# A change to a kernel

A Trainium2 kernel in raw Bass. Each change is traced through the code before it is run; then its result is given, and at the end why.

## The inputs

The reference program's inputs, by name, type and shape:

~~~text
L0_attn_x: float32 [4, 512, 256]
L0_attn_Wx: float32 [512, 256]
L0_attn_Wz: float32 [512, 256]
L0_attn_WB: float32 [8192, 256]
L0_attn_WC: float32 [8192, 256]
L0_attn_Wdt: float32 [64, 256]
L0_attn_Wlam: float32 [64, 256]
L0_attn_Wth: float32 [4096, 256]
L0_attn_A_log: float32 [64]
L0_attn_Bn_w: float32 [128]
L0_attn_Cn_w: float32 [128]
L0_attn_B_bias: float32 [64, 128]
L0_attn_C_bias: float32 [64, 128]
L0_attn_Wout: float32 [256, 512]
L0_ffn_Wr: float32 [64, 256]
L0_ffn_Wg: float32 [64, 256, 96]
L0_ffn_Wu: float32 [64, 256, 96]
L0_ffn_Wd: float32 [64, 96, 256]
~~~

## The kernel

This version passes the check below. Parts that the changes do not touch are left out, as marked.

~~~python
from contextlib import ExitStack, nullcontext
import numpy as np
import concourse.bass as bass
from concourse import mybir
F32 = mybir.dt.float32
F32R = mybir.dt.float32r
I32, U32 = mybir.dt.int32, mybir.dt.uint32
ALU = mybir.AluOpType
ACT = mybir.ActivationFunctionType
AX_X = mybir.AxisListType.X
P = 128
BATCH, SEQ, D = 4, 512, 256
# ... lines 13 to 15 left out
TT = SEQ // P
# ... lines 17 to 26 left out
NH, HP, NS = 64, 8, 128
NP = NH // 2
CL = 64
NC = SEQ // CL
DIN = NH * HP
KI = DIN // P
# ... lines 33 to 41 left out
class Signal:
    def __init__(self, every, ctx, nc, name, ahead=0, unit=1):
        self.sem, self.first, self.unit = ctx.enter_context(nc.semaphore(name)), 1 + ahead, unit
        every.append(self)
    def at(self, n):
        return n * self.unit + self.first
def split_matmul(e, dst, pairs, start, stop):
    n, c, ins = len(pairs) * 3, 0, None
    for (ah, al), (mh, ml) in pairs:
        for a, m in ((ah, mh), (al, mh), (ah, ml)):
            ins = e.matmul(dst, a, m, start=start and c == 0, stop=stop and c == n - 1,
                           skip_group_check=not (start and stop))
            c += 1
    return ins
def build(nc, x_in, w_gu, w_down, w_router, w_att, w_x, w_z, w_dtl, w_dth, a_log, w_out, bias_in, norm_w_in,
          rank_in, ident_in, cst_in, out):
    with ExitStack() as ctx:
# ... lines 59 to 68 left out
        bank = [psum(f"bank{i}", [P, SEQ])[:, :] for i in range(4)]
        cs_sn = psum("cs_sn", [P, 2, SEQ])
        bank += [cs_sn[:, i, :] for i in range(2)] + [psum(f"bank{i}", [P, SEQ])[:, :] for i in (6, 7)]
        sb = sb_in(ctx)
        xs = sb("xs", [P, BATCH, KD, SEQ])
        xn = sb("xn", [P, KD, SEQ + 2])
        xh, xl = sb("xh", [P, KD, SEQ], F32R), sb("xl", [P, KD, SEQ], F32R)
        xc, sq = sb("xc", [P, KD, SEQ]), sb("sq", [P, KD, SEQ])
        std, rstd = sb("std", [P, TT]), sb("rstd", [P, TT])
        eps_ln, eps_nm, magic, half_pi = (sb(n, [P, 1]) for n in ("eps_ln", "eps_nm", "magic", "half_pi"))
        mean_w = sb("mean_w", [P, P])
        ident = sb("ident", [P, P])
        wr_sb = sb("wr_sb", [P, KD, NE])
        CST = {}
        at_col = 0
        for n, w in (("shift_mask", SEQ), ("diag_mask", CL), ("last_row", 1), ("head_mask", 4),
                     ("chunk_mask", 2), ("one_hot", 62)):
            CST[n] = (at_col, w)
            at_col += w
        cst = sb("cst", [P, at_col])
        constant = lambda n: cst[:, CST[n][0]:CST[n][0] + CST[n][1]]
        one_hot = constant("one_hot")
        before, every = sb("before", [P, P], F32R), sb("every", [P, P], F32R)
        col = sb("col", [P, 2])
        idx = sb("idx", [P, NH2 * RT * TOPK], U32)
        w8 = sb("w8", [P, NH2 * RT, TOPK])
        owner = sb("owner", [1, NRB], I32)
        need = sb("need", [1, NE // 4 + NH2], I32)
        rest0 = sb("rest0", [P, NE])
        full0, own0 = sb("full0", [P, 1]), sb("own0", [P, 1])
        keep = sb("keep", [P, RT, D])
        ic = [sb(f"ic{i}", [P, 1], U32) for i in range(2)]
        with ExitStack() as ffn_ctx:
            sb = sb_in(ffn_ctx)
            wgu = sb("wgu", [P, NE, KD, NI2])
            std1, rstd1 = sb("std1", [P, TT]), sb("rstd1", [P, TT])
            lmax, wsum, wrec = sb("lmax", [P, RT]), sb("wsum", [P, RT]), sb("wrec", [P, RT])
            top, slot8 = sb("top", [P, RT, TOPK]), sb("slot8", [P, RT, TOPK])
            nblk, cumb, base, past, delta, limit, part_of = (
                sb(n, [P, NE]) for n in ("nblk", "cumb", "base", "past", "delta", "limit", "part_of"))
            needf = sb("needf", [1, NE // 4])
            last_group = sb("last_group", [1, 1])
            ecol = sb("ecol", [P, 1])
            xt = [keep, sb("xt1", [P, RT, D])]
            rank_raw = xt[1][:, :, :].rearrange("p t d -> p (t d)")[:, 0:2 * P + 2]
            xg = [xh[:, :, :].bitcast(F32).rearrange("p k (b d) -> p (k b) d", d=D), xl[:, :, :].bitcast(F32).rearrange("p k (b d) -> p (k b) d", d=D),
                  sb("xg2", [P, 4, D])]
            slot, nth, fourth = (sb(n, [P, RT * TOPK]) for n in ("slot", "nth", "fourth"))
            wd = [sb(f"wd{i}", [NI, D]) for i in range(NWD)]
            xgT = [sb(f"xgT{i}", [P, KD, P]) for i in range(3)]
            sg, hh = ([sb(f"{n}{i}", [P, NI]) for i in range(2)] for n in ("sg", "hh"))
            hT = [sb(f"hT{i}", [NI, P]) for i in range(2)]
            ys = [sb(f"ys{i}", [P, 4, D]) for i in range(NYS)]
            with ExitStack() as route_ctx:
                sb = sb_in(route_ctx)
                xn1, xc1, sq1 = (sb(n, [P, KD, SEQ]) for n in ("xn1", "xc1", "sq1"))
                lg, ex, rest = (sb(n, [P, RT, NE]) for n in ("lg", "ex", "rest"))
                comb = rest
                chosen = sb("chosen", [P, RT, NE], F32R)
            rows_of = lambda a: [a[:, i, j * D:(j + 1) * D] for i in range(KD) for j in range(SEQ // D)]
            flat = lambda a: a[:, :, :].rearrange("p t n -> p (t n)")
            yk = [[a[:, k, :] for k in range(TOPK)] for a in xt] + [
                rows_of(xc) + rows_of(sq), rows_of(xc1) + rows_of(sq1)]
            acc = rows_of(xn1) + [flat(a)[:, i * D:(i + 1) * D] for a in (lg, ex) for i in range(2)]
        xd, yd = (nc.dram_tensor(n, [SLOTS, D], F32, kind="Internal").ap() for n in ("xd", "yd"))
        watt_dram = nc.dram_tensor("watt_dram", [NP, P, 2, ATW], F32R, kind="Internal").ap().bitcast(F32)
        attn_ctx = ctx
        sb = sb_in(attn_ctx)
        xbc = [sb(f"xbc{i}", [P, 4, SEQ]) for i in range(4)]
# ... lines 138 to 144 stand in the diff
        x1p = [sb(f"x1p{i}", [P, P]) for i in range(4)]
        xwp = [sb(f"xwp{i}", [P, P]) for i in range(2)]
        st_in = bank[7][:, 0:ENDW]
        st = sb("st", [P, 32 * NC])
        ysb = sb("ysb", [P, TT, DIN])
        decay_t = sb("decay_t", [P, NC, NP, 2])
        dt_bc, al_bc = ([sb(f"{n}{i}", [P, SEQ]) for i in range(2)] for n in ("dt_bc", "al_bc"))
        end_bc = [sb(f"end_bc{i}", [P, ENDW]) for i in range(4)]
        rr_bc = [sb(f"rr_bc{i}", [P, 4, SEQ]) for i in range(2)]
        wb, th = ([sb(f"{n}{i}", [P, 2, w], F32R) for i in range(2)] for n, w in (("wb", BCW), ("th", THW)))
        wb_raw, th_raw = keep[:, 0:4, :].rearrange("p t d -> p (t d)"), sb("th_raw", [P, D])
        acc4, ykq = keep[:, 4:8, :], sb("ykq", [P, D])
        stage = [ykq, th_raw]
        wx_sb = xbc[3][:, 0:KD, :]
        wz_sb = xbc[0][:, 0:KD, :]
        wo_sb = xbc[0][:, KD:, :].rearrange("p a b -> p (a b)").rearrange("p (f m) -> p f m", f=KI)
        wdtl_sb = xbc[2][:, 0, 0:KD * 2 * NH].rearrange("p (k n) -> p k n", k=KD)
        wdth_sb = xbc[2][:, 1, 0:KD * NH].rearrange("p (k n) -> p k n", k=KD)
# ... lines 163 to 170 stand in the diff
        cinv = sq[:, 0, 0:TT * NH].rearrange("p (t n) -> p t n", t=TT)
        one, cum = sb("one", [P, 1]), sb("cum", [P, SEQ])
        ones = one[:, :].to_broadcast([P, SEQ])
        ytmp = cum[0:CL, 0:SEQ // 2]
        afr = ths
        dth = rot[0][0:NH, 0, :]
        alpha = rot[0][0:NH, 1, :]
        alpha0 = rot[0][0:NH, 2, :]
        dect = rot[0][0:NH, 3, :]
        hrow = rot[1][0:NH, 0:3, :].rearrange("p a b -> p (a b)")[:, 0:ROWW]
        dtk = tmp[:, 0, :].rearrange("p (s t n) -> p s t n", s=2, t=TT)
        lamk = tmp[:, 1, :].rearrange("p (s t n) -> p s t n", s=2, t=TT)
        gam = tmp[:, 2, 0:TT * NH].rearrange("p (t n) -> p t n", t=TT)
# ... lines 184 to 190 stand in the diff
        a_const, a_x = arr("a_const"), arr("a_x")
        a_wgu, a_out = arr("a_wgu"), arr("a_out")
        a_yz = arr("a_yz")
        a_zf, a_sc = [arr(f"a_zf{i}") for i in range(NH2)], soft("a_sc")
        a_sp = [soft(f"a_sp{i}") for i in range(2)]
        a_xg, a_wd, a_ys = ([arr(f"{n}{i}") for i in range(c)] for n, c in (("a_xg", NXG), ("a_wd", NWD), ("a_ys", NYS)))
        a_yk = [soft(f"a_yk{i}") for i in range(2 * RING)]
        e_init, e_phase = ev("e_init"), ev("e_phase")
        e_mean, e_xc, e_sq, e_var, e_std, e_rstd, e_xn, e_xh, e_xl = (
            ev(n) for n in "e_mean e_xc e_sq e_var e_std e_rstd e_xn e_xh e_xl".split())
        e_lg, e_sub, e_ex, e_chain, e_mask, e_rank, e_tc, e_row = (
            ev(n) for n in "e_lg e_sub e_ex e_chain e_mask e_rank e_tc e_row".split())
        e_idx, e_owner, e_w8, e_xtT, e_xt = (ev(n) for n in "e_idx e_owner e_w8 e_xtT e_xt".split())
        e_xgT, e_xe, e_gu, e_sl, e_hh, e_hTm, e_hT, e_dn, e_ys = (
            ev(n) for n in "e_xgT e_xe e_gu e_sl e_hh e_hTm e_hT e_dn e_ys".split())
        e_cm, e_aT = ev("e_cm"), ev("e_aT")
        e_xo = ev("e_xo")
        def unread(e, dst, n):
            for _ in range(n):
                e.matmul(dst.rearrange("p (t n) -> p t n", n=P), before[:, :], every[:, :].unsqueeze(1).to_broadcast([P, TT, P]), start=True, stop=True)
        def end_phase(e, n, turning=0):
            e.drain().then_inc(e_phase.sem, 1)
            unread(e, bank[2][:, :], turning)
            e.wait_ge(e_phase.sem, e_phase.at(5 * (n + 1)))
            e.nop(nofuse=True)
        def stream(s):
            if isinstance(s, int):
                return lambda k: xs[:, s, k, :]
            return lambda k: xs[:, bass.ds(s, 1), k, :].rearrange("p a t -> p (a t)")
        e_rb = ev("e_rb")
        LN_TILES = [(xc, sq, xn, xh, xl, std, rstd, bank[2], bank[3]),
                    (xc1, sq1, xn1, None, None, std1, rstd1, bank[4], bank[5])]
        def layernorm_pe(e, r, streams, turning=False):
            runs = [(r + i, x) + LN_TILES[i] for i, x in enumerate(streams)]
            for r, x, xc, sq, xn, h, l, std, rstd, mb, vb in runs:
                for k in range(KD):
                    ins = e.matmul(mb[:, :], mean_w[:, :], x(k), start=k == 0, stop=k == KD - 1)
                ins.then_inc(e_mean.sem, 1)
            for r, x, xc, sq, xn, h, l, std, rstd, mb, vb in runs:
                unread(e, bank[6][:, :], 10 if turning else 0)
                e.wait_ge(e_sq.sem, e_sq.at(r + 1))
                for t in range(TT):
                    for k in range(KD):
                        ins = e.matmul(vb[:, t:t + 1], sq[:, k, t * P:(t + 1) * P], mean_w[:, 0:1], start=k == 0, stop=k == KD - 1)
                ins.then_inc(e_var.sem, 1)
            for r, x, xc, sq, xn, h, l, std, rstd, mb, vb in runs:
                unread(e, bank[6][:, :], 1 if turning else 0)
                e.wait_ge(e_rstd.sem, e_rstd.at(r + 1))
                for t in range(TT):
                    ins = e.matmul(mb[:, t * P:(t + 1) * P], rstd[:, t:t + 1].to_broadcast([P, P]), ident[:, :], start=True, stop=True)
                ins.then_inc(e_rb.sem, 1)
        def layernorm_dve(e, r, streams, b=None):
            runs = [(r + i, x) + LN_TILES[i] for i, x in enumerate(streams)]
            for r, x, xc, sq, xn, h, l, std, rstd, mb, vb in runs:
                e.wait_ge(e_mean.sem, e_mean.at(r + 1))
                for k in range(KD):
                    ins = e.tensor_tensor(xc[:, k, :], x(k), mb[:, :], ALU.subtract)
                ins.then_inc(e_xc.sem, 1)
            for r, x, xc, sq, xn, h, l, std, rstd, mb, vb in runs:
                e.wait_ge(e_std.sem, e_std.at(r + 1))
                e.reciprocal(rstd[:, :], std[:, :]).then_inc(e_rstd.sem, 1)
            for r, x, xc, sq, xn, h, l, std, rstd, mb, vb in runs:
                e.wait_ge(e_rb.sem, e_rb.at(r + 1))
                for k in range(KD):
                    e.tensor_tensor(xn[:, k, 0:SEQ], xc[:, k, :], mb[:, :], ALU.mult).then_inc(e_xn.sem, 1)
            for r, x, xc, sq, xn, h, l, std, rstd, mb, vb in runs if b is not None else ():
                for k in range(KD):
                    e.wait_ge(e_xh.sem, e_xh.at(KD * b + k + 1))
                    e.tensor_tensor(l[:, k, :], xn[:, k, 0:SEQ], h[:, k, :].bitcast(F32), ALU.subtract).then_inc(e_xl.sem, 1)
        def layernorm_act(e, r, streams, b=None):
            runs = [(r + i, x) + LN_TILES[i] for i, x in enumerate(streams)]
            for r, x, xc, sq, xn, h, l, std, rstd, mb, vb in runs:
                e.wait_ge(e_xc.sem, e_xc.at(r + 1))
                e.activation(sq[:, :, :], xc[:, :, :], ACT.Square).then_inc(e_sq.sem, 1)
            for r, x, xc, sq, xn, h, l, std, rstd, mb, vb in runs:
                e.wait_ge(e_var.sem, e_var.at(r + 1))
                e.activation(std[:, :], vb[:, 0:TT], ACT.Sqrt, bias=eps_ln[:, 0:1]).then_inc(e_std.sem, 1)
# ... lines 268 to 277 left out
        per_half = lambda a, h, n: a[:, h * n:h * n + n] if isinstance(h, int) else a[:, bass.ds(h * n, n)]
        def route_pe(e, g, h, r):
# ... lines 280 to 298 left out
            e.matmul(rkb[:, :], before[:, :], chosen[:, :, :].rearrange("p t n -> p (t n)"), start=True, stop=False, skip_group_check=True)
            for t in range(RT - 1):
                n = RT - 1 - t
                e.matmul(rkb[:, (t + 1) * NE:].rearrange("p (t n) -> p t n", n=NE), every[:, :],
                         chosen[:, t, :].unsqueeze(1).to_broadcast([P, n, NE]), start=False, stop=t == RT - 2, skip_group_check=True)
# ... lines 304 to 484 left out
        def token_dve(e, g, t):
            u, s, c = GI[g] * RT + t, (g % NH2) * SG + t // TT, slice(t % TT * P, t % TT * P + P)
# ... lines 487 to 493 left out
        def blocks_pe(e, c):
# ... lines 495 to 509 left out
            def gate_up(n, v):
# ... lines 511 to 513 left out
                for k in range(KD):
                    w = wgu[:, v, k, :] if isinstance(v, int) else wgu[:, bass.ds(v, 1), k, :].rearrange("p a c -> p (a c)")
# ... lines 516 to 603 left out
        def blocks_sp(e, c):
# ... lines 605 to 622 left out
            def load_down(n, v):
                if B + n >= NWD:
                    e.wait_ge(e_dn.sem, e_dn.at(B + n - NWD + 1))
                e.dma_start(wd[(B + n) % NWD][:, :], w_down[v] if isinstance(v, int) else w_down[bass.ds(v, 1), :, :].rearrange("a i d -> (a i) d")).then_inc(a_wd[(B + n) % NWD].sem, 16)
# ... lines 627 to 688 left out
        def ffn_sp(e, c):
            for i in range(4):
                n = slice(i * NE // 4, (i + 1) * NE // 4)
# ... lines 692 to 699 left out
        gathers = lambda b: isinstance(b, int)
        def index_pool(e, n, q, j, first):
            c = bass.ds(first + q, 1) if not isinstance(first + q, int) else slice(first + q, first + q + 1)
# ... lines 703 to 710 left out
        def gather_turn_dve(e, b, n, q, it, j):
            tile = bass.ds(it >> 1, 1) if not isinstance(it, int) else slice(it >> 1, (it >> 1) + 1)
            w = w8[:, :, :].rearrange("p t k -> p (t k)")
            c = RT * TOPK + b * NP + q
            w = w[:, c:c + 1] if isinstance(c, int) else w[:, bass.ds(c, 1)]
# ... lines 716 to 744 left out
        def zero_fill_sp(e, h, w):
            n = NE // 4
            for first in ((0, NE) if h == 0 else (NRB,)):
                rows = xd[first * P:(first + NE) * P, :].rearrange("(p b) d -> p (b d)", p=P)
# ... lines 749 to 751 left out
        a_r1, a_r2, a_roww = arr("a_r1"), arr("a_r2"), arr("a_roww")
# ... lines 753 to 759 left out
        is_first = lambda b: isinstance(b, int) and b == 0
        pair_of = lambda a, q: a[q] if isinstance(q, int) else a[bass.ds(q, 1)].rearrange(
# ... lines 762 to 766 left out
        e_G, e_M, e_bte, e_bt = ev("e_G"), ev("e_M", 1), ev("e_bte"), ev("e_bt", 4)
        e_S, e_H, e_Y, e_yev = ev("e_S", 1), ev("e_H", 2), ev("e_Y", 3), ev("e_yev")
        e_pj, e_X, e_ssm, e_sr = ev("e_pj", 4), ev("e_X", 2), ev("e_ssm", 1), ev("e_sr")
# ... lines 770 to 773 left out
        SSB, YB = bank[2], bank[3]
# ... lines 775 to 779 left out
        def prep_pe(e, b, r):
# ... lines 781 to 794 left out
            first = None if is_first(b) else (b - 1) * (NP // 2) + 1
            A_pe(e, b * NP, 0, first, [0, 1, 2])
            unread(e, bank[2][:, :], 16)
            A_pe(e, b * NP, 0, first, [3])
            A_pe(e, b * NP + 1, 1, first, [0, 1])
            ss_pe(e, b * NP, 0)
            A_pe(e, b * NP + 1, 1, first, [2, 3])
# ... lines 802 to 804 left out
            for k in range(NC):
                ins = e.matmul(W[2][CL:P, k * CL:(k + 1) * CL], dect[:, k * CL:(k + 1) * CL], ident[0:NH, 0:NH],
# ... lines 807 to 812 left out
            T_pe(e, b * NP, 0, first)
# ... lines 814 to 816 left out
        def prep_act(e, b):
# ... lines 818 to 830 left out
            e.activation(hm(sp_e), hm(sp_e), ACT.Exp, scale=-1.0)
            e.activation(tm(sp_e), tm(sp_e), ACT.Exp, scale=-1.0).then_inc(e_pc.sem, 1)
# ... lines 833 to 835 left out
            e.activation(neg_a[:, :], neg_a[:, :], ACT.Copy, scale=-1.0).then_inc(e_pc.sem, 1)
# ... lines 837 to 842 left out
            e.activation(alpha, dth, ACT.Exp, scale=neg_a[:, 0:1]).then_inc(e_pc.sem, 1)
# ... lines 844 to 847 left out
            src = W[2][CL:P, :].rearrange("p (k a q) -> p k q a", k=NC, a=2)
            e.activation(decay_t[CL:P, :, :, :], src, ACT.Copy).then_inc(e_p3.sem, 1)
# ... lines 850 to 858 left out
        def prep_dve(e, b):
# ... lines 860 to 894 left out
            ends = dect.rearrange("p (k c) -> p k c", k=NC)[:, 1:NC - 1, CL - 1]
# ... lines 896 to 916 left out
            e.memset(YB[CL:P, 0:2 * PW], 0.0).then_inc(e_z0.sem, 1)
# ... lines 918 to 964 left out
        def attn_load_sp(e, b):
            wb_load_sp(e, b, 0, 0)
            th_load_sp(e, b, 0, 0)
            for dst, src in ((wx_sb, w_x), (wdtl_sb, w_dtl), (wdth_sb, w_dth),
                             (bias, bias_in), (norm_w, norm_w_in), (neg_a, a_log)):
# ... lines 970 to 987 left out
        def prep_sp(e, b):
            e.wait_ge(e_p4.sem, e_p4.at(b + 1))
            e.nop(nofuse=True)
            for a in range(2):
                r = slice(a * NP, (a + 1) * NP)
# ... lines 993 to 995 left out
                    dst = row_dram[:, kp, SEQ + a * (SEQ // 2):SEQ + (a + 1) * (SEQ // 2)]
                    s4 = hrow[r, SEQ:2 * SEQ].rearrange("p (t k c) -> p t k c", t=TT, k=2)
                    e.dma_start(dst.rearrange("q (t c) -> q t c", t=TT), s4[:, :, kp, :]).then_inc(a_roww.sem, 16)
            R_sp1(e, b * (NP // 2))
            e.wait_ge(a_roww.sem, a_roww.at(8 * (b + 1)))
            e.nop(nofuse=True)
            dt_sp(e, 0, 0)
            al_sp(e, 0, 0)
            R_sp2(e, b * (NP // 2), 0)
            dt_sp(e, 1, 1)
            R_sp3(e, b * (NP // 2), 0)
            end_sp(e, 0, 0)
            al_sp(e, 1, 1)
            end_sp(e, 1, 1)
        def row_sp(e, dst, q, cols, sem):
            for a in range(2):
                src = row_dram[q] if isinstance(q, int) else row_dram[bass.ds(q, 1)].rearrange("a r w -> (a r) w")
                half = slice(CL * a, CL * a + CL)
                e.dma_start(dst[half, :], src[a:a + 1, cols].to_broadcast([CL, cols.stop - cols.start])).then_inc(sem, 16)
        def dt_sp(e, q, j):
            row_sp(e, dt_bc[j % 2], q, slice(0, SEQ), a_dt[j % 2].sem)
        def al_sp(e, q, j):
            row_sp(e, al_bc[j % 2], q, slice(SEQ, 2 * SEQ), a_al[j % 2].sem)
        def end_sp(e, q, j):
            row_sp(e, end_bc[j % 4], q, slice(2 * SEQ, ROWW), a_end[j % 4].sem)
        def T_pe(e, m, j, cnt):
            if cnt is None:
                e.wait_ge(e_ths.sem, e_ths.at(m + 1))
            else:
                e.wait_ge(a_th[j % 2].sem, a_th[j % 2].at(cnt))
            e.wait_ge(e_nfr.sem, e_nfr.at(m))
            split_matmul(e, W[2][:, :], [(pair_w(th[j % 2], 0, k), xpair[k]) for k in range(KD)], True, True).then_inc(e_th.sem, 1)
        def T_dve1(e, m, j, cnt):
            e.wait_ge(e_th.sem, e_th.at(m + 1))
            e.wait_ge(a_dt[j % 2].sem, a_dt[j % 2].at(2 * cnt))
            e.scalar_tensor_tensor(W[2][:, :], W[2][:, :], float(1 / (2 * np.pi)), dt_bc[j % 2][:, :], ALU.mult, ALU.mult).then_inc(e_tu.sem, 1)
            e.wait_ge(e_tu.sem, e_tu.at(m + 1))
            e.wait_ge(e_nfr.sem, e_nfr.at(m))
            e.tensor_tensor_scan(cum[:, :], ones, W[2][:, :], 0.0, ALU.mult, ALU.add).then_inc(e_cum.sem, 1)
        def T_dve2(e, m, j):
            e.wait_ge(e_rnd.sem, e_rnd.at(m + 1))
            e.wait_ge(e_cs.sem, e_cs.at(m))
            e.wait_ge(e_cum.sem, e_cum.at(m + 1))
            e.scalar_tensor_tensor(nfr[:, :], W[2][:, :], MAGIC, cum[:, :], ALU.subtract, ALU.subtract).then_inc(e_nfr.sem, 1)
        def T_act2(e, m, j):
            e.wait_ge(e_cum.sem, e_cum.at(m + 1))
            e.wait_ge(e_nfr.sem, e_nfr.at(m))
            e.activation(W[2][:, :], cum[:, :], ACT.Identity, bias=magic[:, 0:1]).then_inc(e_rnd.sem, 1)
        def T_act3(e, m, j):
            e.wait_ge(e_nfr.sem, e_nfr.at(m + 1))
            e.activation(afr[:, :], nfr[:, :], ACT.Abs).then_inc(e_afr.sem, 1)
            e.wait_ge(e_t.sem, e_t.at(2 * m))
            e.activation(cs_sn[:, 1, :], nfr[:, :], ACT.Sin, scale=-TWO_PI)
            e.wait_ge(e_afr.sem, e_afr.at(m + 1))
            e.activation(cs_sn[:, 0, :], afr[:, :], ACT.Sin, scale=-TWO_PI, bias=half_pi[:, 0:1]).then_inc(e_cs.sem, 1)
        by_turns = lambda i: XBANK[i % 2]
        behind_transposes = lambda i: XBANK[i % 2]
        def A_pe(e, m, j, cnt, parts=range(4), of=by_turns):
            if parts[0] == 0 and cnt is None:
                e.wait_ge(e_wbs.sem, e_wbs.at(m + 1))
            elif parts[0] == 0:
                e.wait_ge(a_wb[j % 2].sem, a_wb[j % 2].at(cnt))
            for i in parts:
                if of is by_turns:
                    e.wait_ge(e_X.sem, e_X.at(4 * m + i - 1))
                elif i < 2:
                    e.wait_ge(e_bt.sem, e_bt.at(2 * (m - 4) + 1 + i))
                else:
# ... lines 1064 to 1078 stand in the diff
                e.wait_ge(e_t.sem, e_t.at(2 * (m - 3)))
# ... lines 1080 to 1093 stand in the diff
        def R_sp1(e, gm):
            e.wait_ge(e_sr.sem, e_sr.at(gm + 1))
# ... lines 1096 to 1102 stand in the diff
            e.dma_start(rr_dram[par].rearrange("r (c w) -> (r c) w", w=32), rc[:, :]).then_inc(a_r2.sem, 16)
        def R_sp3(e, gm, par):
            e.wait_ge(a_r2.sem, a_r2.at(gm + 1))
            e.nop(nofuse=True)
            e.wait_ge(e_xcc.sem, e_xcc.at(2 * (gm - 1)))
            e.nop(nofuse=True)
            for a in range(2):
                src = rr_dram[par].rearrange("(g a) t -> a g t", a=2)[a:a + 1]
                e.dma_start(rr_bc[par][CL * a:CL * a + CL, :, :], src.to_broadcast([CL, 4, SEQ])).then_inc(a_rr[par].sem, 16)
        def F_dve1(e, n, j, cnt):
            e.wait_ge(e_X.sem, e_X.at(4 * (n + 1)))
            par = (j // 2) % 2
            if j % 2 == 0:
                e.wait_ge(a_rr[par].sem, a_rr[par].at(2 * cnt))
            for ty, dst in ((0, e_xb), (1, e_xcc)):
                r = rr_bc[par][:, 2 * ty + j % 2, :]
                both = xbc[j][:, 2 * ty:2 * ty + 2, :]
                e.tensor_tensor(both, both, r.unsqueeze(1).to_broadcast([P, 2, SEQ]), ALU.mult).then_inc(dst.sem, 1)
        def F_dve2(e, n, j, cnt):
            p2, dk = j % 2, dks[j % 2]
            e.wait_ge(a_al[j % 2].sem, a_al[j % 2].at(2 * cnt))
            e.wait_ge(e_M.sem, e_M.at(n - 1))
            e.tensor_tensor_scan(dk, constant("shift_mask"), al_bc[j % 2][:, :], 0.0, ALU.add, ALU.mult).then_inc(e_D.sem, 1)
            e.wait_ge(e_D.sem, e_D.at(n + 1))
            e.wait_ge(e_xp.sem, e_xp.at(n + 1))
            e.wait_ge(e_S.sem, e_S.at(n - 1))
            dend = dk.rearrange("p (c w) -> p c w", w=CL)[:, :, CL - 1:CL].to_broadcast([P, 2 * TT, PW])
            e.scalar_tensor_tensor(xwp[p2][:, :].rearrange("p (c w) -> p c w", w=PW), dend, constant("last_row"),
                                             x1p[j][:, :].rearrange("p (c w) -> p c w", w=PW), ALU.add, ALU.mult).then_inc(e_xw.sem, 1)
        def F_dve3(e, n, j, q, types):
            if types[0] == 0:
                e.wait_ge(e_xcc.sem, e_xcc.at(n + 1))
                e.wait_ge(e_cs.sem, e_cs.at(n + 1))
                e.wait_ge(e_Y.sem, e_Y.at(n - 1))
                e.wait_ge(e_R.sem, e_R.at(n))
            X, R = xbc[j], rot[j % 2]
            for ty in types:
                bias_of = lambda i: bias[:, bass.ds(q, 1) if not isinstance(q, int) else slice(q, q + 1), i:i + 1].rearrange("p a c -> p (a c)")
                for o, i in ((R, 2 * ty), (tmp, 2 * ty + 1)):
                    ins = e.scalar_tensor_tensor(o[:, 2 * ty:2 * ty + 2, :], X[:, i, :].unsqueeze(1).to_broadcast([P, 2, SEQ]),
                                                 bias_of(i), cs_sn[:, :, :], ALU.add, ALU.mult)
                ins.then_inc(e_t.sem, 1)
        def F_pool(e, n, j, types):
            R = rot[j % 2]
            for ty in types:
                e.wait_ge(e_t.sem, e_t.at(2 * n + ty + 1))
                e.tensor_tensor(R[:, 2 * ty, :], R[:, 2 * ty, :], tmp[:, 2 * ty + 1, :], ALU.subtract)
                ins = e.tensor_tensor(R[:, 2 * ty + 1, :], R[:, 2 * ty + 1, :], tmp[:, 2 * ty, :], ALU.add)
            if ty == 1:
                ins.then_inc(e_R.sem, 1)
        e_own, e_Dp = ev("e_own"), ev("e_Dp")
        def own_pool(e, n, q):
            blocks = lambda a: a.rearrange("p (c w) -> p c w", w=CL)
            r = rho[:, bass.ds(2 * q, 2) if not isinstance(q, int) else slice(2 * q, 2 * q + 2), :].rearrange("p a t -> p (a t)")
            e.wait_ge(e_Dp.sem, e_Dp.at(n))
            e.nop(nofuse=True)
            e.tensor_tensor(blocks(own), constant("diag_mask").unsqueeze(1).to_broadcast([P, 2 * TT, CL]), r.unsqueeze(2).to_broadcast([P, 2 * TT, CL]), ALU.mult).then_inc(e_own.sem, 1)
        def D_pool(e, n, j):
            e.wait_ge(e_own.sem, e_own.at(n + 1))
            e.wait_ge(e_xw.sem, e_xw.at(n + 1))
            e.tensor_tensor(dks[j % 2], dks[j % 2], own, ALU.add).then_inc(e_Dp.sem, 1)
        def XP_act(e, n, j, q):
            e.wait_ge(e_Y.sem, e_Y.at(n - 3))
            for dst, src in ((x1p, x1),):
                v = src[:, bass.ds(2 * q, 2) if not isinstance(q, int) else slice(2 * q, 2 * q + 2), :, :]
                for k in range(2):
                    o = dst[j % 4][:, :].rearrange("p (c k d) -> p c k d", c=2 * TT, k=2)[:, :, k, :]
                    in_chunk = constant("chunk_mask")[:, k:k + 1]
                    ins = e.activation(o, v.rearrange("p a t d -> p (a t) d"), ACT.Copy, scale=in_chunk)
            ins.then_inc(e_xp.sem, 1)
        G_of = [W[3][:, 0:SEQ // 2], YB[:, SEQ // 2:]]
        def G_pe(e, p, j):
# ... lines 1175 to 1179 left out
            for t in range(TT):
                for eo in range(2):
                    for a in range(2):
                        h = slice(CL * a, CL * a + CL)
                        for k in (2 * t, 2 * t + 1):
                            o = G_of[a][CL * (k % 2):CL * (k % 2) + CL, CL * t:CL * t + CL]
                            ins = e.matmul(o, R[h, eo, CL * k:CL * k + CL], R[h, 2 + eo, CL * k:CL * k + CL],
                                           start=eo == 0, stop=eo == 1)
            ins.then_inc(e_G.sem, 1)
        def tr_pe(e, p, j, eo, x):
            if eo == 0:
                e.wait_ge(e_R.sem, e_R.at(p + 1))
            e.wait_ge(e_bt.sem, e_bt.at(2 * p + (eo if x == 0 else 0)))
            for t in range(TT):
                ins = e.transpose(XBANK[x][:, t * P:(t + 1) * P], rot[j % 2][:, eo, t * P:(t + 1) * P], ident[:, :])
            ins.then_inc(e_bte.sem, 1)
        def K_act(e, p, j, eo, x):
            e.wait_ge(e_bte.sem, e_bte.at(2 * p + eo + 1))
            e.wait_ge(e_S.sem, e_S.at(p))
            e.activation(btr[:, eo, :], XBANK[x][:, :], ACT.Copy).then_inc(e_bt.sem, 1)
        def K_dve1(e, p, j):
# ... lines 1201 to 1204 left out
            for a in range(2):
                c = slice(a * SEQ // 2, (a + 1) * SEQ // 2)
                ins = e.tensor_tensor(m1[:, c], G_of[a], dk[:, c], ALU.mult)
            ins.then_inc(e_M.sem, 1)
        def K2_pe(e, p, j):
# ... lines 1210 to 1214 left out
            for t in range(TT):
                nk = 2 if t < TT - 1 else 1
                for eo in range(2):
                    for a in range(2):
                        h = slice(CL * a, CL * a + CL)
                        i = xw[:, a, t, :].rearrange("p (k d) -> p k d", k=2)[:, 0:nk, :]
                        ins = e.matmul(S[h, eo, 2 * t + 1:2 * t + 1 + nk, :], btr[:, eo, t * P + CL * a:t * P + CL * a + CL], i, start=True, stop=True)
            ins.then_inc(e_S.sem, 1)
        def K_dve2(e, p, j, cnt):
# ... lines 1224 to 1226 left out
            for a in range(2):
                h = slice(CL * a, CL * a + CL)
                ins = e.tensor_tensor_scan(st[h, ENDW * a:ENDW * a + ENDW], end_bc[j % 4][h, :], st_in[h, :], 0.0, ALU.mult, ALU.add)
            ins.then_inc(e_H.sem, 1)
        def Y_pe(e, p, j, yev):
# ... lines 1232 to 1237 left out
            for i in range(2 * (NC - 1)):
                k, eo = 1 + i // 2, i % 2
                if i < 2 * TT:
                    a, t = i // TT, i % TT
                    o = y[0:CL, 2 * t:2 * t + 2, w + HP * a:w + HP * a + HP]
                    e.matmul(o, m1[:, (a * TT + t) * CL:(a * TT + t + 1) * CL], c4(x1p[j][:, :])[:, a * TT + t],
                             start=True, stop=True)
                ins = e.matmul(y[CL:P, k, w:w + PW].rearrange("p (a d) -> p a d", a=2), R[:, 2 + eo, CL * k:CL * k + CL], hist[:, eo, :, :, k], start=eo == 0, stop=eo == 1)
            ins.then_inc(e_Y.sem, 1)
        def Y_dve(e, p, q2, n, nfr_done):
            e.wait_ge(e_Y.sem, e_Y.at(p + 1))
            if isinstance(q2, int):
                dec, cols = decay_t[CL:P, :, q2:q2 + 2, :], slice(q2 * PW, (q2 + 2) * PW)
            else:
                dec, cols = decay_t[CL:P, :, bass.ds(q2, 2), :], bass.ds(q2 * PW, 2 * PW)
            dec = dec.rearrange("p k q a -> p k (q a)").unsqueeze(3).to_broadcast([CL, NC, 4, HP])
            e.wait_ge(e_nfr.sem, e_nfr.at(nfr_done))
            e.tensor_tensor(y4(ytmp), y4(Y_of[CL:P, :]), dec, ALU.mult).then_inc(e_ym.sem, 1)
            e.wait_ge(e_ym.sem, e_ym.at(n + 1))
            for h in range(2):
                of = lambda a: a.rearrange("p (t h w) -> p t h w", t=TT, h=2)[:, :, h, :]
                ins = e.tensor_tensor(ysb[h * CL:(h + 1) * CL, :, cols], of(ytmp), of(Y_of[0:CL, :]), ALU.add)
            ins.then_inc(e_yev.sem, 1)
        e_ym = ev("e_ym")
        def in_turn(j, first, last):
# ... lines 1263 to 1266 left out
            K = not (first and j == 0)
            return T, A, SS, RG, K
        def turn_pe(e, b, it, first, last):
            N, Q, NB = b * NP + it * UN, it * UN, NP // UN
            for j in range(UN):
                n, q, p, jp = N + j, Q + j, N + j - 1, (j - 1) % UN
                T, A, SS, RG, K = in_turn(j, first, last)
                ac = None if is_first(b) else (b - 1) * (NP // 2) + it * 2 + (j + 3) // 2 + 1
                tc = None if is_first(b) else (b - 1) * (NP // 2) + it * 2 + (j + 2) // 2 + 1
                Y = not (first and j < 2)
# ... lines 1277 to 1283 left out
                if last and j == 2:
                    unread(e, SSB[:, :], 8)
# ... lines 1286 to 1291 left out
                if last and j == 1:
                    e.wait_ge(e_sr.sem, e_sr.at((b + 1) * (NP // 2)))
                    e.nop(nofuse=True)
                if last and j >= 1:
                    unread(e, SSB[:, :], 18 if j == 1 else 2)
# ... lines 1297 to 1302 left out
        def turn_act(e, b, it, first, last):
            N, Q, NB = b * NP + it * UN, it * UN, NP // UN
            for j in range(UN):
                n, q, p, jp = N + j, Q + j, N + j - 1, (j - 1) % UN
                T, A, SS, RG, K = in_turn(j, first, last)
                gm = b * (NP // 2) + it * 2 + j // 2
                if not gathers(b):
                    stage_act(e, b, n, q, it, j)
                if not (first and j == 0):
# ... lines 1312 to 1314 left out
                if RG:
                    R_act(e, gm + 1)
# ... lines 1317 to 1336 left out
        def turn_pool(e, b, it, first, last):
            N, Q, NB = b * NP + it * UN, it * UN, NP // UN
            for j in range(UN):
                n, q, p, jp = N + j, Q + j, N + j - 1, (j - 1) % UN
                T, A, SS, RG, K = in_turn(j, first, last)
                gm = b * (NP // 2) + it * 2 + j // 2
# ... lines 1343 to 1353 left out
        def turn_dve(e, b, it, first, last):
            N, Q, NB = b * NP + it * UN, it * UN, NP // UN
            for j in range(UN):
                n, q, p, jp = N + j, Q + j, N + j - 1, (j - 1) % UN
                T, A, SS, RG, K = in_turn(j, first, last)
                gm = b * (NP // 2) + it * 2 + j // 2
                if T:
                    T_dve1(e, n + 1, j + 1, b * (NP // 2) + it * 2 + (j + 1) // 2 + 1)
                if is_first(b) and not (first and j == 0) and not (last and j >= 1):
                    wb_low_dve(e, q + 3, j - 1)
                if is_first(b) and not (first and j == 0) and not (last and j >= 2):
# ... lines 1365 to 1370 left out
                if j % 2 == 1 and not (first and j == 1):
                    Y_dve(e, n - 2, q - 3, b * (NP // 2) + it * 2 + (j - 3) // 2, n + 1 + T)
                F_dve1(e, n, j, b * NB + it + 1)
                if RG:
                    R_dve(e, gm + 1)
# ... lines 1376 to 1381 left out
        def turn_sp(e, b, it, first, last):
            N, Q, NB = b * NP + it * UN, it * UN, NP // UN
            for j in range(UN):
                n, q, p, jp = N + j, Q + j, N + j - 1, (j - 1) % UN
                T, A, SS, RG, K = in_turn(j, first, last)
                gm = b * (NP // 2) + it * 2 + j // 2
# ... lines 1388 to 1409 left out
                if RG:
                    R_sp1(e, gm + 1)
# ... lines 1412 to 1415 left out
                if RG:
                    R_sp2(e, gm + 1, (j // 2 + 1) % 2)
                    R_sp3(e, gm + 1, (j // 2 + 1) % 2)
        def pairs_pe(e, b):
# ... lines 1420 to 1433 left out
            unread(e, SSB[:, :], 2)
# ... lines 1435 to 1441 left out
            T_act3(e, N, 0)
            if is_first(b):
                th_high_act(e, 2, 0, 1)
                wb_high_act(e, 3, 1, 1)
            A_act(e, N + 2, 2, [2, 3])
            e.wait_ge(e_x12.sem, e_x12.at(b + 1))
            XP_act(e, N, 0, 0)
            turn_act(e, b, 0, True, False)
            with e.Fori(1, NB - 1) as it:
                turn_act(e, b, it, False, False)
            turn_act(e, b, NB - 1, False, True)
            p, j = N + NP - 1, UN - 1
            K_act(e, p, j, 0, 0)
            z_act(e, b, 2)
            K_act(e, p, j, 1, 0)
            z_act(e, b, 3)
        def pairs_pool(e, b):
            N, NB, G = b * NP, NP // UN, b * (NP // 2)
            if gathers(b):
                e.memset(acc4, 0.0).then_inc(e_az.sem, 1)
            e.wait_ge(e_x12.sem, e_x12.at(b + 1))
            e.nop(nofuse=True)
            own_pool(e, N, 0)
            turn_pool(e, b, 0, True, False)
            with e.Fori(1, NB - 1) as it:
                turn_pool(e, b, it, False, False)
            turn_pool(e, b, NB - 1, False, True)
        def pairs_dve(e, b):
            N, NB, G = b * NP, NP // UN, b * (NP // 2)
            T_dve1(e, N, 0, G + 1)
            T_dve2(e, N, 0)
            if is_first(b):
                th_low_dve(e, 2, 0)
            if is_first(b):
                wb_low_dve(e, 3, 1)
            turn_dve(e, b, 0, True, False)
            with e.Fori(1, NB - 1) as it:
                turn_dve(e, b, it, False, False)
            turn_dve(e, b, NB - 1, False, True)
            p, j = N + NP - 1, UN - 1
            K_dve1(e, p, j)
            K_dve2(e, p, j, (b + 1) * NB)
            Y_dve(e, p, NP - 2, (b + 1) * (NP // 2) - 1, N + NP)
        def pairs_sp(e, b):
            N, NB, G = b * NP, NP // UN, b * (NP // 2)
            e.wait_ge(e_th.sem, e_th.at(N + 1))
            e.nop(nofuse=True)
            th_load_sp(e, b, 2, 0)
            turn_sp(e, b, 0, True, False)
            with e.Fori(1, NB - 1) as it:
                turn_sp(e, b, it, False, False)
            turn_sp(e, b, NB - 1, False, True)
            e.wait_ge(e_t.sem, e_t.at(2 * (N + NP - 3)))
            e.nop(nofuse=True)
            e.dma_start(wz_sb, w_z).then_inc(a_tw.sem, 16)
            e.dma_start(wo_sb, w_out).then_inc(a_tw.sem, 16)
            if is_first(b):
                for i in range(2):
                    e.wait_ge(a_wst[i].sem, a_wst[i].at(NP // 2))
                    e.wait_ge(a_tst[i].sem, a_tst[i].at(NP // 2))
        def z_pe(e, b, f):
            e.wait_ge(a_tw.sem, a_tw.at(2 * (b + 1)))
            if f == 0:
                e.wait_ge(e_X.sem, e_X.at(4 * (b + 1) * NP))
            else:
                e.wait_ge(e_sz.sem, e_sz.at(KI * b + f))
            for k in range(KD):
# ... lines 1509 to 1515 stand in the diff
            e.wait_ge(e_sz.sem, e_sz.at(KI * (b + 1)))
            unread(e, SSB[:, :], 6)
            e.wait_ge(e_yev.sem, e_yev.at((b + 1) * (NP // 2)))
            for f in range(KI):
                for t in range(TT):
                    ins = e.transpose(bank[f][:, t * P:(t + 1) * P], ysb[:, t, f * P:(f + 1) * P], ident[:, :])
                ins.then_inc(e_yT.sem, 1)
            if gathers(b):
                tokens_pe(e, b)
            unread(e, bank[5][:, :], 5)
            e.wait_ge(e_gt.sem, e_gt.at(KI * (b + 1)))
            for m in range(KD):
                for f in range(KI):
                    ins = e.matmul(bank[4 + m][:, :], wo_sb[:, f, m * P:(m + 1) * P], gated[:, f, :], start=f == 0, stop=f == KI - 1)
                ins.then_inc(e_o.sem, 1)
        def tail_dve(e, b, s):
            e.wait_ge(e_Y.sem, e_Y.at((b + 1) * NP))
            for f in range(KI):
                e.wait_ge(e_sz.sem, e_sz.at(KI * b + f + 1))
                e.wait_ge(e_yT.sem, e_yT.at(KI * b + f + 1))
                e.tensor_tensor(gated[:, f, :], silu_z[f], bank[f][:, :], ALU.mult).then_inc(e_gt.sem, 1)
            if gathers(b):
                tokens_dve(e, b)
            for m in range(KD):
                e.wait_ge(e_o.sem, e_o.at(KD * b + m + 1))
                e.tensor_tensor(stream(s)(m), stream(s)(m), bank[4 + m][:, :], ALU.add)
        NCONST = 4
        LNF = NH2 * SG
        ln_run = lambda scan: LNF if scan < SG else LNF + SG
        seq_of = lambda a, n: a[n:n + 1, :, :, :].rearrange("a p k t -> (a p) k t")
        block = ctx.enter_context(nc.Block())
        def start_signals(e, n):
            for v in signals[n::5]:
                if v.first:
                    e.sem_inc(v.sem, v.first)
        @block.tensor
        def _(e):
            start_signals(e, 0)
            pe_regs.extend(e.alloc_register(f"pe_owner{i}") for i in range(4))
            e.wait_ge(a_const.sem, a_const.at(NCONST))
            e.wait_ge(e_init.sem, e_init.at(3))
            e.wait_ge(a_x.sem, a_x.at(BATCH))
            ffn_pe(e, 0, 0)
            end_phase(e, 0)
            for scan in range(SG + 1):
                if scan == SG:
                    route_pe(e, NH2, 0, LNF + SG)
                    end_phase(e, SG + 1)
                with (nullcontext(scan) if scan < SG else e.Fori(SG, BATCH)) as b:
                    layernorm_pe(e, b + ln_run(scan), [stream(b)], True)
                    unread(e, bank[6][:, :], 3)
                    e.wait_ge(e_xn.sem, e_xn.at(KD * (b + ln_run(scan) + 1)))
                    prep_pe(e, b, b + ln_run(scan))
                    pairs_pe(e, b)
                    tail_pe(e, b)
                    end_phase(e, b + 1 + scan // SG, 18)
            ffn_pe(e, 1, LNF + BATCH)
            end_phase(e, BATCH + 2)
        @block.scalar
        def _(e):
            start_signals(e, 1)
            e.wait_ge(a_const.sem, a_const.at(NCONST))
            e.activation(before[:, :], rank_raw[:, 0:P], ACT.Copy)
            e.activation(every[:, :], rank_raw[:, P:2 * P], ACT.Copy)
            e.activation(col[:, :], rank_raw[:, 2 * P:], ACT.Copy).then_inc(e_init.sem, 1)
            e.wait_ge(e_init.sem, e_init.at(3))
            ffn_act(e, 0, 0)
# ... lines 1583 to 1595 left out
        def _(e):
# ... lines 1597 to 1599 left out
            e.memset(eps_nm[:, :], EPS_NORM)
# ... lines 1601 to 1665 left out
def arrays_of(a):
# ... lines 1667 to 1670 left out
    def tiles(w, eo):
        w = w.reshape(NP, 2, -1, eo, D).transpose(0, 3, 4, 1, 2).reshape(NP, eo, KD, P, P)
# ... lines 1673 to 1675 left out
    per_row = lambda v: v.reshape(NP, 2, NS // 2, 2).transpose(1, 2, 0, 3).reshape(P, NP, 2)
    bias = np.concatenate([per_row(a["L0_attn_B_bias"]), per_row(a["L0_attn_C_bias"])], axis=2)
    nw = np.concatenate([np.tile(a[w].reshape(NS // 2, 2), (2, 1)) for w in ("L0_attn_Bn_w", "L0_attn_Cn_w")], axis=1)
    by_parity = lambda v: v.reshape(NP, 2, -1).transpose(1, 0, 2).reshape(NH, -1)
    t = np.arange(SEQ) % CL
    shift = (t[None] == p[:, None] % CL + 1).astype(np.float32)
    diag = (t[None, :CL] == p[:, None] % CL).astype(np.float32)
    last = (p % CL == CL - 1).astype(np.float32)[:, None]
    head = p[:, None] // CL == np.tile(np.arange(2), 2)[None]
    chunk = p[:, None] // CL == np.arange(2)[None]
    one_hot = np.zeros((P, 62))
    one_hot[p, 30 + p // CL] = 1.0
    cst = np.concatenate([v.reshape(P, -1) for v in (shift, diag, last, head, chunk, one_hot)], axis=1)
    arrays = {
# ... lines 1690 to 1700 left out
        "bias_in": bias,
# ... lines 1702 to 1718 left out
~~~

## The check

Each version is built for the chip and then run in the instruction-level simulator with its race detector on. The run must end, and the outputs must be finite and agree with the reference within bounds. A version can fail by a data race, a semaphore race, a deadlock, NaN or inf, wrong values, a read of memory that it has not written, or a refusal by the build. The simulator fills memory that was never written with NaN and refuses most reads of bytes that still belong to an earlier tile. The race detector takes semaphore waits and drains, with what follows from them, as order. Queue order serves between TensorE's matmuls and transposes, except in the row-tile case below; on another engine it does not order a compute instruction's write after an earlier compute instruction's read, whatever the distance. It also counts as data races, when nothing orders them, two engines on one PSUM bank and 32-partition quadrant, reads included; two matmuls from different row tiles of one tiling mode into one bank and quadrant; and two Pool instructions in which different Q7 cores both read or both write the same 16 partitions, the cores being counted from each operand's start partition. A wait on an engine's compute instruction covers its earlier compute instructions. Most reads of SBUF or PSUM bytes last written under another tensor's name are refused, padding included.

## Change 1, to the kernel above

~~~diff
--- before.py
+++ after.py
@@ -138,7 +138,8 @@
         rot = [sb(f"rot{i}", [P, 4, SEQ]) for i in range(2)]
         tmp = sb("tmp", [P, 4, SEQ])
         ths, nfr = (sb(n, [P, SEQ]) for n in ("ths", "nfr"))
-        sq4 = sb("sq4", [P, 4, SEQ])
+        sq4 = [sb(f"sq4_{i}", [P, 4, SEQ]) for i in range(2)]
+        stdr = sb("stdr", [P, SEQ])
         btr = sb("btr", [P, 2, SEQ])
         x1 = sb("x1", [P, NH, TT, HP])
         rho = sb("rho", [P, NH, TT])
@@ -163,8 +164,6 @@
         neg_a = sb("neg_a", [NH, 1])
         bias = sb("bias", [P, NP, 4])
         norm_w = sb("norm_w", [P, 4])
-        stdr = decay_t[0:36, :, :, :].rearrange("p k q a -> p (k q a)")
-        NORM_ROWS = slice(28, 36)
         rc_in, rc = sb("rc_in", [P, 32]), sb("rc", [P, 32])
         dks = [xc[:, i, :] for i in range(2)]
         m1, own = sq[:, 0, :], sq[:, 1, :]
@@ -184,7 +183,7 @@
         oml = tmp[:, 2, TT * NH:].rearrange("p (t n) -> p t n", t=TT)
         dlt = tmp[:, 3, 0:TT * NH].rearrange("p (t n) -> p t n", t=TT)
         coef = tmp[:, 3, TT * NH:].rearrange("p (t n) -> p t n", t=TT)
-        silu_z = [sq4[:, f, :] for f in range(KI)]
+        silu_z = [sq4[0][:, f, :] for f in range(KI)]
         gated = rot[1]
         row_dram = nc.dram_tensor("row_dram", [NP, 2, ROWW], F32, kind="Internal").ap()
         rr_dram = [nc.dram_tensor(f"rr_dram{i}", [8, SEQ], F32, kind="Internal").ap() for i in range(2)]
@@ -1064,15 +1063,18 @@
                     e.wait_ge(e_X.sem, e_X.at(4 * m + i - 1))
                 split_matmul(e, of(i)[:, :], [(pair_w(wb[j % 2], i, k), xpair[k]) for k in range(KD)],
                              True, True).then_inc(e_pj.sem, 1)
+        half = lambda m: m // 2 if isinstance(m, int) else m >> 1
         def ss_pe(e, m, j):
+            e.wait_ge(e_X.sem, e_X.at(4 * (m + 1)))
             if j % 2 == 0:
-                e.wait_ge(e_sr.sem, e_sr.at(m // 2 if isinstance(m, int) else m >> 1))
-            e.wait_ge(e_X.sem, e_X.at(4 * (m + 1)))
+                e.nop(nofuse=True)
+                return
+            e.wait_ge(e_sr.sem, e_sr.at(half(m)))
             for eo in range(2):
-                for ty in range(2):
-                    first = 30 - 28 * (1 - ty) - 2 * (j % 2)
-                    ins = e.matmul(SSB[32 * ty:32 * ty + 32, :], one_hot[:, first:first + 32], sq4[:, 2 * ty + eo, :],
-                                   start=j % 2 == 0 and eo == 0, stop=j % 2 == 1 and eo == 1, skip_group_check=True)
+                for g in range(4):
+                    first = 30 * (g % 2)
+                    ins = e.matmul(SSB[32 * g:32 * g + 32, :], one_hot[:, first:first + 32], sq4[g % 2][:, 2 * (g // 2) + eo, :],
+                                   start=eo == 0, stop=eo == 1, skip_group_check=True)
             ins.then_inc(e_ssm.sem, 1)
         def A_act(e, m, j, parts=range(4), of=by_turns):
             if parts[0] == 0:
@@ -1080,14 +1082,14 @@
             for i in parts:
                 e.wait_ge(e_pj.sem, e_pj.at(4 * m + i + 1))
                 e.activation(xbc[j % 4][:, i, :], of(i)[:, :], ACT.Copy, scale=norm_w[:, i:i + 1])
-                e.wait_ge(e_ssm.sem, e_ssm.at(m))
-                e.activation(sq4[:, i, :], of(i)[:, :], ACT.Square).then_inc(e_X.sem, 1)
+                e.wait_ge(e_ssm.sem, e_ssm.at(half(m)))
+                e.activation(sq4[j % 2][:, i, :], of(i)[:, :], ACT.Square).then_inc(e_X.sem, 1)
         def R_act(e, gm):
-            e.wait_ge(e_ssm.sem, e_ssm.at(2 * (gm + 1)))
-            e.wait_ge(a_r1.sem, a_r1.at(gm))
-            e.activation(stdr, SSB[0:36, :], ACT.Sqrt, scale=1.0 / NS, bias=eps_nm[0:36, 0:1]).then_inc(e_sr.sem, 1)
+            e.wait_ge(e_ssm.sem, e_ssm.at(gm + 1))
+            e.wait_ge(a_r1.sem, a_r1.at(2 * gm))
+            e.activation(stdr[:, :], SSB[:, :], ACT.Sqrt, scale=1.0 / NS, bias=eps_nm[:, 0:1]).then_inc(e_sr.sem, 1)
         def R_dve(e, gm):
-            e.wait_ge(a_r1.sem, a_r1.at(gm + 1))
+            e.wait_ge(a_r1.sem, a_r1.at(2 * (gm + 1)))
             e.wait_ge(a_r2.sem, a_r2.at(gm))
             e.reciprocal(rc[:, :], rc_in[:, :]).then_inc(e_rc.sem, 1)
         e_rc = ev("e_rc")
@@ -1096,7 +1098,8 @@
             e.nop(nofuse=True)
             e.wait_ge(e_rc.sem, e_rc.at(gm))
             e.nop(nofuse=True)
-            e.dma_start(rc_in[:, :], stdr[NORM_ROWS, :].rearrange("r (c w) -> r c w", w=32)).then_inc(a_r1.sem, 16)
+            for h in range(2):
+                e.dma_start(rc_in[CL * h:CL * h + CL, :], stdr[CL * h + 30:CL * h + 34, :].rearrange("r (c w) -> r c w", w=32)).then_inc(a_r1.sem, 16)
         def R_sp2(e, gm, par):
             e.wait_ge(e_rc.sem, e_rc.at(gm + 1))
             e.nop(nofuse=True)
@@ -1509,7 +1512,7 @@
                 ins = e.matmul(XBANK[1][:, :], wz_sb[:, k, f * P:(f + 1) * P], xn[:, k, 0:SEQ], start=k == 0, stop=k == KD - 1)
             ins.then_inc(e_z.sem, 1)
         def z_act(e, b, f):
-            e.wait_ge(e_ssm.sem, e_ssm.at((b + 1) * NP))
+            e.wait_ge(e_ssm.sem, e_ssm.at((b + 1) * (NP // 2)))
             e.wait_ge(e_z.sem, e_z.at(KI * b + f + 1))
             e.activation(silu_z[f], XBANK[1][:, :], ACT.Silu).then_inc(e_sz.sem, 1)
         def tail_pe(e, b):
~~~

### Trace

1. The hunks in order.
 - `sq4` becomes a list of two [P,4,SEQ] tensors, and a new `stdr` [P,SEQ] is added.
 - The old `stdr` view over `decay_t[0:36]` and `NORM_ROWS` go.
 - `silu_z` views `sq4[0]`.
 - `ss_pe`: an even pair only waits and issues a nop; an odd pair sums both pairs into the four 32-row groups of `SSB` (bank 2), with one `e_ssm` increment per two pairs.
 - `A_act` waits `e_ssm.at(half(m))` and writes `sq4[j % 2]`.
 - `R_act` waits `e_ssm.at(gm + 1)` and `a_r1.at(2 * gm)`, and reads all 128 rows. `R_dve` waits `a_r1.at(2 * (gm + 1))`.
 - `R_sp1` issues two DMAs instead of one.
 - `z_act` waits `(b + 1) * (NP // 2)`.

2. Does the growth fit? It is 8192 + 2048 = 10240 bytes per partition. `acc` needs RT*NE ≥ 512, and `rkb` fills columns up to RT*NE; `keep[:, 4:8, :]` with RT = 8 gives NE = 64. `wb_raw` holds 1024 words and `th_raw` 256, so BCW = 1024 and THW = 256 are taken. ENDW = 128 follows from `st` being 32*NC = 256 wide for two halves. NRB is taken as 128.
 - Outer tensors: xs 16384, xn 4112, xh/xl 8192, xc/sq 8192, std/rstd/eps 48, mean_w/ident/wr_sb 1536, cst 2580, before/every 1024, col 8, idx/w8 1024, owner 512, need 72, rest0 256, full0/own0 8, keep 8192, ic 8: 52148.
 - Attention tensors after the change: xbc 32768, rot 16384, tmp 8192, ths/nfr 4096, sq4 16384, stdr 2048, btr 4096, x1 8192, rho 1024, x1p 2048, xwp 1024, st 1024, ysb 8192, decay_t 2048, dt/al 8192, end_bc 2048, rr_bc 16384, wb 16384, th 4096, th_raw/ykq 2048, cum 2048, and neg_a, bias, norm_w, rc_in, rc, one 792: 159512.
 - Total 211660. The Trainium skill's SBUF page gives 224 KiB less 16 KiB, about 208 KiB. That leaves about 1,200 bytes. Padding some twenty small tensors to 32 bytes costs about 500. It fits, narrowly, provided the inferred constants hold. The FFN scope closes before these allocations and does not grow.

3. Do the sums land in the rows that the DMA takes? `one_hot[p, 30 + p // CL] = 1`. For g even, `first` = 0, so the ones lie at window columns 30 and 31; for g odd, `first` = 30, so columns 0 and 1.
 - g=0: pair 0, type 0, rows 30, 31. g=1: pair 1, type 0, rows 32, 33.
 - g=2: pair 0, type 1, rows 94, 95. g=3: pair 1, type 1, rows 96, 97.
 - The DMA reads 30:34 for h=0 and 94:98 for h=1, four rows of 16 chunks into 64 partitions each.
 - Old order: type 0 rows 28..31 (pair 0 at 28, pair 1 at 30), type 1 rows 32..35, read as 28:36. Same order of eight rows, so `rc_in` holds the same layout and `R_sp2`/`R_sp3` need no change.

4. Are the four accumulation groups in one bank safe? The loop is eo outer, g inner: four starts, then four accumulations. The Trainium skill's PSUM page says `first_mm` clears the bank only in the quadrants written. Each group writes exactly one quadrant, so no start clears another's bits. All use K = 128 from partition 0, so the row tile is the same and only column tiles 0/32/64/96 differ; the TensorE page lists these output starts as legal. All 128 rows receive data before `R_act` reads them. Rows without a one hold 0, and Sqrt(eps) is finite.

5. `e_ssm` counts. `ahead` only raises `first`, and `start_signals` supplies the same amount, so at(n) means n increments. Trips:
 - m=0,1: A_act waits at(0), free.
 - m=2,3: at(1), met by `ss_pe(1)`, which read both old halves of group 0.
 - m=31: at(15), met by `ss_pe(29)`.
 - m=32 of the next sequence: at(16), met by `ss_pe(31)`.
 Every overwrite of `sq4[m % 2]` follows its reader. `j % 2` equals m's parity because NP = 32 and UN is a multiple of 4 or the like (`it * 2` groups per turn, so UN = 4).

6. Does the odd call see the even pair's squares? It waits `e_X.at(4 * (m + 1))` for the odd m, which includes the four increments of the even one. ACT increments on the producing instruction. Closed.

7. SSB reuse: the odd `ss_pe` waits `e_sr.at(half(m))`. For m=3 that is at(1), `R_act(0)` finished. The even call no longer has this wait; who else on PE writes bank 2 meanwhile? The printed `unread(e, SSB...)` calls in the last turn begin at j=1, behind `e_sr.at((b + 1) * (NP // 2))`; j=2 and the calls after it come later in the queue. The call in `prep_pe` and the next layernorm follow the phase end. None sits between an even and an odd call of a live group on the printed lines. Closed.

8. Is there a cycle? `R_act(gm)` waits for `ss_pe` of pair 2gm+1, the same event as the old count 2(gm+1). `ss_pe` of the next odd pair waits for that `R_act`; formerly the preceding even pair did. `A_act` of an even pair waits for the same earlier odd sum, and of an odd pair for an earlier one than before. No changed wait adds a new edge. The `e_sr` wait now falls after `e_X` of the odd pair; does `A_act` of the odd pair depend on something behind it? It needs `e_pj` of its own `A_pe`, issued earlier in program order for the sum to work at all. The even call no longer blocks that PE queue, so it is looser.

9. `a_r1`: two DMAs of 16 per group. `R_dve` waits for both, 2(gm+1). `R_act(gm)` waits for both reads of the former `stdr`. New DMAs follow `e_rc.at(gm)`, hence after `R_dve` saw the full count, so no later DMA can fill an earlier wait. The two destinations are disjoint halves, 0:64 and 64:128.

10. `z_act` waits (b+1)*16 sums: all sums of the sequence, so Silu may overwrite `sq4[0]`. The next sequence's `A_act` follows `end_phase`, after DVE has read `silu_z`. `stdr` is written whole before any DMA reads it and no longer shares bytes with `decay_t`, whose `[CL:P]` writer is unchanged. `half(m)` on a register is the shift that `ss_pe` used already.

11. Weighing: rows, counts, quadrants and buffer reuse agree. The riskiest access is the odd sum's write over `SSB` against `R_act`'s 128-row read, closed by `e.wait_ge(e_sr.sem, e_sr.at(half(m)))`. What stays open is the space margin of about 1 KiB, which rests on inferred constants. A pass is expected; a refusal for space is the next likeliest.

Verdict before the run: it passes the check (chance of passing: 83 in 100).

### Result

The version passed the check.

## Why change 1 passed

A near version failed with a data race:

~~~text
PsumBankConflict: PSUM bank conflict (core 0): PE WRITE(bank0) and the earlier Activation READ(bank0) both use PSUM bank 0, partitions 0-31, and nothing orders them: the earlier instruction is Activation instruction #648 and engine PE is only synchronized with Activation instructions through #646.
Prior Instruction I-17428 : ACT Activation wait:S[e_ssm]>=3 out=[dt.float32@sq4_0_set+1024:[[2048, 128], [1, 512]]] in=[dt.float32@bank0_set:[[512, 128], [1, 512]], 0, 1, 0] func=ActivationFunctionType.Square  update:S[e_X]++1
[cut]
~~~

From that version to this one:

~~~diff
--- before.py
+++ after.py
@@ -1066,8 +1066,9 @@
         half = lambda m: m // 2 if isinstance(m, int) else m >> 1
         def ss_pe(e, m, j):
+            e.wait_ge(e_X.sem, e_X.at(4 * (m + 1)))
             if j % 2 == 0:
+                e.nop(nofuse=True)
                 return
             e.wait_ge(e_sr.sem, e_sr.at(half(m)))
-            e.wait_ge(e_X.sem, e_X.at(4 * (m + 1)))
             for eo in range(2):
                 for g in range(4):
~~~

The place most easily broken is the even call of `ss_pe`. It now computes nothing, yet its `e.wait_ge(e_X.sem, e_X.at(4 * (m + 1)))` also tells PE that ACT has finished reading the projection banks. In the near version an even pair returned before that wait.

Its message shows the loss. ACT's Square into `sq4_0_set+1024`, reading `bank0_set` under `wait:S[e_ssm]>=3`, fits pair 2, part 2: 1024 is 2 × 512, and `at(half(2))` is 1 + 2 = 3. PE was ordered only through #646, ahead of that Square. `A_pe` for part 3 waits `e_X.at(4 * 2 + 3 - 1)`, ten increments, which reaches only the Square of part 1; #646 is likely the end of `wb_high_act(e, 3, 1, 1)`, which stands just before `A_act(e, N + 2, 2, [2, 3])`.

The PE writer is cut from the message. Likely it is `A_pe` of pair 3 with `behind_transposes`: its part 0 waits `e_wbs.at(3 + 1)` for its weights and `e_bt.at(2 * (3 - 4) + 1 + 0)`, already met, but no `e_X`. The call site is left out.

In this version the even call waits for twelve increments, so all four Squares of pair 2 are done; the wait stands ahead of the early return, on the nop's side. The kernel before the change was protected by the same unconditional wait. The rule, two engines on one bank and quadrant needing order, is in the check's text, the message and the Trainium skill's PSUM page.

On a chip. No chip run of this version is shown, and a pass in the simulator leaves that open.

The trace in hindsight. The pass was forecast, but the reason that keeps it was missed. Steps 6 and 7 treat the `e_X` wait as a guard for the odd sum and the `e_sr` wait as the guard for bank 2; neither follows bank 0, whose ACT reads the even wait also covers.

Step 8 is false in "The even call no longer blocks that PE queue": the even call still waits for 4(m + 1) increments of `e_X`, twelve for pair 2; only `e_sr` was dropped there. Step 1 had it right.

Step 2's total, 52148 + 159512 = 211660, recounts; it rests on inferred constants, and the pass settles that the build had space. Step 7 rests partly on left-out PE lines in the turns.

To carry over. When a change empties a call on a queue, list what each wait in it orders for later instructions of that queue, above all reads of PSUM banks that later matmuls or transposes overwrite.
